# A change to a kernel

A Trainium2 kernel in Tile for eight cores. Each change is traced through the code before it is run; then its result is given, and at the end why.

## The inputs

The reference program's inputs, by name, type and shape, before any split over the cores:

~~~text
x: bfloat16 [8, 512, 32, 32]
L0_conv_gn_w: bfloat16 [512]
L0_conv_gn_b: bfloat16 [512]
L0_conv_qkv_w: bfloat16 [1536, 512]
L0_conv_qkv_b: bfloat16 [1536]
L0_conv_proj_w: bfloat16 [512, 512]
L0_conv_proj_b: bfloat16 [512]
L1_conv_gn_w: bfloat16 [512]
L1_conv_gn_b: bfloat16 [512]
L1_conv_wq: bfloat16 [512, 512]
L1_conv_bq: bfloat16 [512]
L1_conv_wk: bfloat16 [512, 512]
L1_conv_bk: bfloat16 [512]
L1_conv_wv: bfloat16 [512, 512]
L1_conv_bv: bfloat16 [512]
L1_conv_wp: bfloat16 [512, 512]
L1_conv_bp: bfloat16 [512]
~~~

## The kernel

This version passes the check below. Parts that the changes do not touch are left out, as marked.

~~~python
# ... lines 1 to 3 stand in the diff
import concourse.bass as bass
from concourse.replica_groups import get_cc_xor_peer_info
from concourse.kernels.custom_comms.mesh import tile_mesh_allgather_device
F32 = mybir.dt.float32
BF16 = mybir.dt.bfloat16
I32 = mybir.dt.int32
I16 = mybir.dt.int16
ALU = mybir.AluOpType
ACTF = mybir.ActivationFunctionType
AX = mybir.AxisListType
EN = mybir.EngineType
G8 = [list(range(8))]
# ... lines 16 to 18 left out
BLK = 256
NB = 4
BLOCKS = [256] * 4
SENDS = [(b, (c, c + 1)) for b in range(3) for c in (0, 2)] + [(3, (c,)) for c in range(4)]
UNITS = [(j, n0, w) for j in range(4) for n0, w in ((0, 384), (384, 384), (768, 256))]
# ... lines 24 to 31 left out
class Consts:
    pass
def setup_consts(tc, pool):
    nc = tc.nc
# ... lines 36 to 65 stand in the diff
    nc.gpsimd.memset(K.e0[0:1, :], 1.0)
def gather_stats(tc, sp, st, n, tag):
    allst = sp.tile([128, 8, 2 * n], F32, name=f"allst{tag}")
    tile_mesh_allgather_device(tc, allst[:], st[:], "R p f -> S p R f", replica_groups=G8)
    return allst
def quant_params(tc, K, sp, ps, allst, n, tag):
# ... lines 72 to 74 left out
    nc.vector.tensor_reduce(red[:], allst[:].rearrange("p r f -> p f r"), axis=AX.X, op=ALU.max)
    pt = ps.tile([128, 512], F32, name="pt", tag="ps")
    nc.tensor.transpose(pt[0:w, 0:128], red[:], K.idf)
    gm = sp.tile([w, 1], F32, name=f"gm{tag}")
    nc.vector.tensor_reduce(gm[:], pt[0:w, 0:128], axis=AX.X, op=ALU.max)
    yield
    gmb = sp.tile([w, 128], F32, name=f"gmb{tag}")
    nc.vector.tensor_scalar(gmb[:], K.onesf[0:w, :], gm[:, 0:1], None, op0=ALU.mult)
    pb = ps.tile([128, 512], F32, name="pb", tag="ps")
    if n == 2:
        rhs = K.sel[0:4, :]
    else:
        rhs = K.sel1[0:2, :]
# ... lines 88 to 168 left out
def body_safe(tc, ins, outs, K):
    safe = True
    nc = tc.nc
    PX = "s" if safe else "f"
    out = outs[0]
    PSUM = bass.MemoryType.PSUM
    big = tc.tile_pool(name=PX + "persist", bufs=1)
    with big as pp, tc.tile_pool(name=PX + "psc", bufs=2, space=PSUM) as psc, tc.tile_pool(
        name=PX + "ps", bufs=4, space=PSUM
    ) as ps:
        x1 = [pp.tile([128, 1024], F32, name=f"x1_{t}") for t in range(4)]
        fold = pp.tile([128, 8, 8, 64], BF16, name="fold")
# ... lines 181 to 184 left out
        with tc.tile_pool(name=PX + "p1", bufs=1) as p1:
# ... lines 186 to 189 left out
            wn = [p1.tile([128, 4, 512], BF16, name=f"wn{i}") for i in range(3)]
            wv_ = ins["L0_conv_qkv_w"].rearrange("(j h t c) k -> t h c j k", h=2, t=3, c=64)
            for i in range(3):
                for h2 in range(2):
                    eng = nc.scalar if i == 0 else nc.sync
# ... lines 195 to 209 left out
            for i, r in enumerate(rows):
                dst = vec[i * 4 : i * 4 + 4, :]
                if len(r.shape) == 3:
                    dst = dst.rearrange("p (h c) -> p h c", h=2)
# ... lines 214 to 221 left out
            w1q = p1.tile([128, 4, 512], BF16, name="w1q")
            nc.sync.dma_start(out=w1q[:], in_=ins["L1_conv_wq"].rearrange("(t p) c -> p t c", p=128))
            w1v = p1.tile([128, 4, 512], BF16, name="w1v")
            nc.sync.dma_start(out=w1v[:], in_=ins["L1_conv_wv"].rearrange("(t p) c -> p t c", p=128))
            w1k = p1.tile([128, 4, 64], BF16, name="w1k")
# ... lines 227 to 233 left out
            bvec = p1.tile([128, 8], BF16, name="bvec")
# ... lines 235 to 244 left out
            gsc, gbi = group_affine(tc, K, sm, ps, mv, gw, gb, "0")
# ... lines 246 to 253 left out
            wT = [p1.tile([128, 4, 512], BF16, name=f"wT{i}") for i in range(3)]
            pT = p1.tile([128, 4, 512], BF16, name="pT")
            def transpose_w(dst, src, k, eng):
                pw = ps.tile([128, 512], BF16, name="pw", tag="ps")
                for j in range(4):
                    nc.tensor.transpose(pw[:, j * 128 : (j + 1) * 128], src[:, j, k * 128 : (k + 1) * 128], K.idb[:])
                if eng == "act":
                    nc.scalar.copy(dst[:, k, :], pw[:])
                else:
                    nc.vector.tensor_copy(dst[:, k, :], pw[:])
# ... lines 264 to 266 left out
            raw = [[p1.tile([128, 1024], BF16, name=f"raw{i}_{j}") for j in range(4)] for i in range(2)]
            st = sm.tile([128, 4], F32, name="stqk")
            for i in range(2):
                mx = p1.tile([128, 1024], BF16, name=f"mx{i}")
                mn = p1.tile([128, 1024], BF16, name=f"mn{i}")
                cb = (cqb, ckb)[i]
# ... lines 273 to 304 left out
            vmx = p1.tile([128, 512], BF16, name="vmx")
            vmn = p1.tile([128, 512], BF16, name="vmn")
# ... lines 307 to 326 left out
            with tc.tile_pool(name=PX + "y", bufs=2) as yp:
# ... lines 328 to 354 left out
                w1pT = p1.tile([128, 4, 64], BF16, name="w1pT")
# ... lines 356 to 359 left out
                fmine = p1.tile([128, 8, 64], BF16, name="fmine")
                fbm = p1.tile([1, 2, 64], BF16, name="fbm")
                pf = ps.tile([128, 512], F32, name="pf", tag="ps")
# ... lines 363 to 374 left out
                pf2 = ps.tile([128, 512], F32, name="pf2", tag="ps")
# ... lines 376 to 389 left out
                fbp = p1.tile([128, 2, 64], BF16, name="fbp")
                fbg = p1.tile([128, 2, 8, 64], BF16, name="fbg")
# ... lines 392 to 409 left out
            with tc.tile_pool(name=PX + "att", bufs=2) as ap:
# ... lines 411 to 426 left out
                def scores_safe(u, c):
# ... lines 428 to 430 left out
                    h2, tt = divmod(c, 4)
# ... lines 432 to 455 left out
                def av_chunk(u, c):
                    j, n = divmod(u, 2)
                    h2, tt = divmod(c, 4)
                    hd = 2 * j + h2
                    if tt == 0:
                        av[u, h2] = ps.tile([128, 4, 65], F32, name="av", tag="ps")
# ... lines 462 to 514 left out
        with tc.tile_pool(name=PX + "l1", bufs=1) as lp, tc.tile_pool(name=PX + "l1b", bufs=2) as lb:
# ... lines 516 to 540 left out
            vp = lp.tile([128, 8, 512], BF16, name="vp")
# ... lines 542 to 556 left out
            P1 = {}
            rinv = {}
            fl = lp.tile([128, 2 * NB + 2], F32, name="fl")
            def l1_scores(b):
                P1[b] = lb.tile([128, 8, BLK], BF16, name="P1", tag="P1")
                n0 = b * BLK
# ... lines 563 to 576 left out
                else:
                    for nt in range(BLK // 128):
                        nn = n0 + nt * 128
# ... lines 580 to 603 left out
            def l1_out(b):
                n0 = b * BLK
                ri, f4 = rinv[b]
                pz = ps.tile([128, 512], F32, name="pz", tag="ps")
                nc.tensor.matmul(pz[:, 0:BLK], lhsT=K.onesb[:], rhs=f4[:, 0], start=True, stop=True)
                nc.vector.reciprocal(ri[:], pz[:, 0:BLK])
                ot = lb.tile([128, 4, BLK], BF16, name="ot", tag="ot")
                for cc2 in range(2):
                    po = ps.tile([128, 2, BLK], F32, name="po", tag="ps")
                    for c in range(2):
                        ct = cc2 * 2 + c
                        for m in range(8):
                            nc.tensor.matmul(
                                po[:, c, :], lhsT=vp[:, m, ct * 128 : (ct + 1) * 128], rhs=P1[b][:, m], start=m == 0, stop=m == 7
                            )
                    tmp = lb.tile([128, 2, BLK], F32, name="tmp", tag="tmp")
                    nc.vector.tensor_tensor(tmp[:], po[:], ri[:].unsqueeze(1).broadcast_to([128, 2, BLK]), op=ALU.mult)
                    for c in range(2):
                        ct = cc2 * 2 + c
                        nc.gpsimd.tensor_tensor(ot[:, ct], tmp[:, c], x1[ct][:, n0 : n0 + BLK], op=ALU.add)
                if not safe:
                    nc.vector.tensor_reduce(fl[:, 2 * b : 2 * b + 1], ri[:], axis=AX.X, op=ALU.max)
                    nc.vector.tensor_reduce(fl[:, 2 * b + 1 : 2 * b + 2], ri[:], axis=AX.X, op=ALU.min)
                return ot
            orr = out.rearrange("b c h w -> b c (h w)").rearrange("b (t p) n -> p b t n", p=128)
            if safe:
                for b in range(NB):
                    l1_scores(b)
                    ot = l1_out(b)
                    tile_mesh_allgather_device(tc, recv[b][:], ot[:], "R p t n -> S p R t n", replica_groups=G8)
                    for t in range(4):
                        nc.sync.dma_start(out=orr[:, :, t, b * BLK : (b + 1) * BLK], in_=recv[b][:, :, t, :])
def body_fast(tc, ins, outs, K):
    nc = tc.nc
    out = outs[0]
    PSUM = bass.MemoryType.PSUM
    with tc.manual_schedule(engines={EN.PE, EN.Activation, EN.DVE}), tc.tile_pool(name="persist", bufs=1) as pp, tc.tile_pool(
        name="psc", bufs=2, space=PSUM
    ) as psc:
        x1 = [pp.tile([128, 1024], F32, name=f"x1_{t}") for t in range(4)]
        fold = pp.tile([128, 8, 8, 64], BF16, name="fold")
        colsG = pp.tile([128, 8], F32, name="colsG")
        colsA = pp.tile([128, 8], F32, name="colsA")
        colsB = pp.tile([128, 24], F32, name="colsB")
        fcol = pp.tile([128, 8], F32, name="fcol")
        st2 = pp.tile([128, 3, 4, 2], F32, name="st2")
        rall = pp.tile([128, 64], F32, name="rall")
# ... lines 651 to 654 left out
        warm = pp.tile([128, 512], BF16, name="warm")
        nc.vector.memset(warm[:], 0.0)
        def warm_pe(n):
# ... lines 658 to 664 stand in the diff
            kp = [p1.tile([128, 1024], BF16, name=f"kp{hd}") for hd in range(8)]
            va = p1.tile([128, 8, 8, 65], BF16, name="va")
            pT = p1.tile([128, 4, 512], BF16, name="pT")
            fmine = p1.tile([128, 8, 64], BF16, name="fmine")
            fbp = p1.tile([128, 2, 64], BF16, name="fbp")
            fbg = p1.tile([128, 2, 8, 64], BF16, name="fbg")
            def quant1(y, src, inv, eng="dve"):
                if eng == "act":
                    nc.scalar.activation(y, src, ACTF.Copy, scale=inv)
                else:
# ... lines 675 to 681 stand in the diff
                    nc.sync.dma_start(out=xt[t][:], in_=xr[t * 128 : (t + 1) * 128, :])
                wn = [p0.tile([128, 4, 512], BF16, name=f"wn{i}") for i in range(3)]
                wv_ = ins["L0_conv_qkv_w"].rearrange("(j h t c) k -> t h c j k", h=2, t=3, c=64)
                vecG = p0.tile([8, 128], BF16, name="vecG")
                vecA = p0.tile([8, 128], BF16, name="vecA")
                vecB = p0.tile([24, 128], BF16, name="vecB")
                qb = ins["L0_conv_qkv_b"].rearrange("(j h t c) -> t j h c", h=2, t=3, c=64)
                def load_rows(dst, i, r):
                    d = dst[i * 4 : i * 4 + 4, :]
                    if len(r.shape) == 3:
                        d = d.rearrange("p (h c) -> p h c", h=2)
                    nc.gpsimd.dma_start(out=d, in_=r)
                def row4(name):
# ... lines 695 to 701 stand in the diff
                    ["L0_conv_proj_b", "L1_conv_gn_w", "L1_conv_gn_b", "L1_conv_bq", "L1_conv_bv", "L1_conv_bp"]
                ):
                    load_rows(vecB, i, row4(nm))
                vbc = p0.tile([128, 512], BF16, name="vbc")
                nc.gpsimd.dma_start(
                    out=vbc[:].rearrange("p (j h c) -> p (j h) c", h=2, c=64),
                    in_=qb[2].rearrange("j h c -> (j h) c").unsqueeze(0).broadcast_to([128, 8, 64]),
                )
# ... lines 710 to 715 stand in the diff
                nc.sync.dma_start(out=w1k[:], in_=ins["L1_conv_wk"].rearrange("(t p) c -> p t c", p=128))
                w1p = p0.tile([64, 512], BF16, name="w1p")
                nc.sync.dma_start(out=w1p[:], in_=ins["L1_conv_wp"][:, :])
                w1v = p0.tile([128, 4, 512], BF16, name="w1v")
                nc.sync.dma_start(out=w1v[:], in_=ins["L1_conv_wv"].rearrange("(t p) c -> p t c", p=128))
                pwn = p0.tile([128, 4, 512], BF16, name="pwn")
                nc.sync.dma_start(out=pwn[:], in_=ins["L0_conv_proj_w"].rearrange("(t p) c -> p t c", p=128))
                for hd in range(8):
                    z = 64 - (hd % 2) * 64
                    nc.gpsimd.memset(kp[hd][z : z + 64, :], 0.0)
# ... lines 726 to 739 stand in the diff
                    return pv
                mv = pp.tile([128, 4, 2], F32, name="mv")
                junk = p0.tile([128, 1024], BF16, name="junk0")
                for t in (0, 2, 3):
                    bs = p0.tile([128, 2, 6], F32, name=f"bs{t}")
# ... lines 745 to 747 left out
                    nc.vector.scalar_tensor_tensor(mv[:, t, 1:2], mv[:, t, 0:1], mv[:, t, 0:1], mv[:, t, 1:2], op0=ALU.mult, op1=ALU.add)
                nc.scalar.activation(junk[:], xt[1][:], ACTF.Identity, scale=1.0 / 1024.0, accum_out=mv[:, 1, 0:1])
                nc.scalar.activation(junk[:], xt[1][:], ACTF.Square, scale=1.0 / 32.0, accum_out=mv[:, 1, 1:2])
                warm_pe(12)
                pv = transpose_vec(vecG, 8)
                nc.scalar.copy(colsG[:], pv[:, 0:8])
                transpose_w(wT[1], wn[1], 0)
# ... lines 755 to 772 stand in the diff
                        nc.vector.tensor_tensor(mx[:, 0:w], mx[:, 0:w], mx[:, w : 2 * w], op=ALU.max)
                        nc.vector.tensor_tensor(mn[:, 0:w], mn[:, 0:w], mn[:, w : 2 * w], op=ALU.min)
                    nc.vector.tensor_reduce(cx, mx[:, 0:w], axis=AX.X, op=ALU.max)
                    nc.vector.tensor_reduce(cn, mn[:, 0:w], axis=AX.X, op=ALU.min, negate=True)
                def project_qk(i, between):
                    mx = p0.tile([128, 1024], BF16, name="mx", tag="mx")
# ... lines 779 to 786 stand in the diff
                                nc.tensor.matmul(
                                    pq[:, sl], lhsT=wT[i][:, k, j * 128 : (j + 1) * 128], rhs=h[k][:, sl], start=k == 0, stop=k == 3
                                )
                        nc.scalar.activation(r[:], pq[:], ACTF.Identity, bias=cb[:, j : j + 1])
# ... lines 791 to 793 left out
                        if j == 1:
                            nc.vector.tensor_tensor(mx[:], raw[i][0][:], r[:], op=ALU.max)
                            nc.vector.tensor_tensor(mn[:], raw[i][0][:], r[:], op=ALU.min)
                        else:
                            nc.vector.tensor_tensor(mx[:, 0:512], r[:, 0:512], r[:, 512:1024], op=ALU.max)
                            nc.vector.tensor_tensor(mn[:, 0:512], r[:, 0:512], r[:, 512:1024], op=ALU.min)
                        minmax_tree(mx, mn, 1024 if j == 1 else 512, stp[:, i, j - 1 : j], stp[:, 2 + i, j - 1 : j])
                vmx = p0.tile([128, 1024], BF16, name="vmx")
                vmn = p0.tile([128, 1024], BF16, name="vmn")
                vv = vraw[:].rearrange("p (a b) c -> p a (b c)", b=2)
                pqv = {}
                def project_v(s2, bias_on_pe, halves=(0, 1)):
                    if 0 in halves:
                        pqv[s2] = psc.tile([128, 1024], F32, name="pq", tag="sc")
                    pq = pqv[s2]
                    for b in halves:
                        s = 2 * s2 + b
                        sl = slice(b * 512, b * 512 + 512)
                        for k in range(4):
                            nc.tensor.matmul(
                                pq[:, sl], lhsT=h[k][:, s * 128 : (s + 1) * 128], rhs=wT[2][:, k, :], start=k == 0, stop=k == 3 and not bias_on_pe
                            )
                        if bias_on_pe:
                            nc.tensor.matmul(pq[:, sl], lhsT=K.e0[:], rhs=vbc[:], start=False, stop=True)
                    if 1 not in halves:
                        return
                    if bias_on_pe:
                        nc.scalar.copy(vv[:, s2], pq[:])
                    else:
                        nc.vector.tensor_tensor(
                            vv[:, s2].rearrange("p (b c) -> p b c", b=2),
                            pq[:].rearrange("p (b c) -> p b c", b=2),
                            vbc[:].unsqueeze(1).broadcast_to([128, 2, 512]),
                            op=ALU.add,
                        )
                def v_minmax(s2):
                    if s2 == 1:
                        nc.vector.tensor_tensor(vmx[:], vv[:, 0], vv[:, 1], op=ALU.max)
                        nc.vector.tensor_tensor(vmn[:], vv[:, 0], vv[:, 1], op=ALU.min)
                    else:
                        nc.vector.tensor_tensor(vmx[:], vmx[:], vv[:, s2], op=ALU.max)
                        nc.vector.tensor_tensor(vmn[:], vmn[:], vv[:, s2], op=ALU.min)
                project_qk(1, lambda j: transpose_w(wT[2], wn[2], j))
                pvb = transpose_vec(vecB, 24)
                nc.scalar.copy(colsB[:], pvb[:, 0:24])
                bvec = p0.tile([128, 8], BF16, name="bvec")
                nc.scalar.copy(bvec[:], pvb[:, 12:20])
                for t in range(4):
                    nc.gpsimd.tensor_scalar(x1[t][:], xt[t][:], cpb[:, t : t + 1], None, op0=ALU.add)
                for s2 in range(2):
                    project_v(s2, False)
                    transpose_w(wT[0], wn[0], 2 * s2)
                    transpose_w(wT[0], wn[0], 2 * s2 + 1)
                v_minmax(1)
                w1pT = p0.tile([128, 4, 64], BF16, name="w1pT")
                def more_transposes(j):
# ... lines 850 to 853 left out
                    if j == 2:
                        pp_ = ps.tile([128, 512], BF16, name="pp_", tag="ps")
                        for d in range(4):
                            nc.tensor.transpose(pp_[:, d * 64 : (d + 1) * 64], w1p[:, d * 128 : (d + 1) * 128], K.idb[0:64, 0:64])
                        nc.scalar.copy(w1pT[:].rearrange("p a b -> p (a b)"), pp_[:, 0:256])
                project_qk(0, more_transposes)
# ... lines 860 to 923 stand in the diff
                aT = {}
                def scores(i):
                    (j, n0, w), s = STEPS[i]
                    pq = psc.tile([128, 2, 512], F32, name="pq", tag="sc")
                    for h2 in range(2):
                        nc.tensor.matmul(
                            pq[:, h2, 0:w],
                            lhsT=kp[2 * j + h2][:, s * 128 : (s + 1) * 128],
                            rhs=q[j][:, n0 : n0 + w],
# ... lines 933 to 935 left out
                    PT[i] = rp.tile([128, 2, 384], BF16, name="PT", tag="PT")
                    nc.scalar.activation(PT[i][:, :, 0:w], pq[:, :, 0:w], ACTF.Exp, scale=ereg)
                def av_step(i):
                    (j, n0, w), s = STEPS[i]
# ... lines 940 to 946 stand in the diff
                                av[u][:, tt * 2 + h2, :],
                                lhsT=PT[i][:, h2, tt * 128 : (tt + 1) * 128],
                                rhs=va[:, s, 2 * j + h2, :],
                                start=s == 0 and tt == 0 and h2 == 0,
# ... lines 951 to 953 left out
                    if s == 7:
                        asb[u] = ap.tile([128, 6, 64], BF16, name="asb", tag="asb")
                        m = 2 * nt
                        r0 = j * 16 + n0 // 64
                        rr = rall[:, r0 : r0 + m]
                        a = av[u]
                        nc.vector.reciprocal(rr, a[:, 0:m, 64])
                        nc.vector.tensor_tensor(asb[u][:, 0:m, :], a[:, 0:m, 0:64], rr.unsqueeze(2).broadcast_to([128, m, 64]), op=ALU.mult)
                def proj_t(u):
                    w = UNITS[u][2]
                    pt = pm.tile([128, 512], BF16, name="pta", tag="pm")
                    for tt in range(w // 128):
                        nc.tensor.transpose(
                            pt[:, tt * 128 : (tt + 1) * 128], asb[u][:, 2 * tt : 2 * tt + 2].rearrange("p h c -> p (h c)"), K.idb[:]
                        )
                    aT[u] = ap.tile([128, 384], BF16, name="aT", tag="aT")
                    nc.vector.tensor_scalar(aT[u][:, 0:w], pt[:, 0:w], sv[:, 0:1], None, op0=ALU.mult)
                def proj_o(u, o):
                    j, n0, w = UNITS[u]
                    pj = pm.tile([128, 512], F32, name="pj", tag="pm")
                    nc.tensor.matmul(pj[:, 0:w], lhsT=pT[:, j, o * 128 : (o + 1) * 128], rhs=aT[u][:, 0:w], start=True, stop=True)
                    xs = x1[o][:, n0 : n0 + w]
                    if j < 3:
                        nc.vector.tensor_tensor(xs, pj[:, 0:w], xs, op=ALU.add)
                    else:
                        nc.vector.scalar_tensor_tensor(xs, pj[:, 0:w], 1.0, xs, op0=ALU.mult, op1=ALU.add, accum_out=st2[:, u - 9, o, 0:1])
                def squares(u, o):
                    j, n0, w = UNITS[u]
                    jk = ap.tile([128, 384], BF16, name="junk", tag="junk")
                    nc.scalar.activation(jk[:, 0:w], x1[o][:, n0 : n0 + w], ACTF.Square, accum_out=st2[:, u - 9, o, 1:2])
                def v_quant(s2):
                    yv = ap.tile([128, 1024], I16, name="yv", tag="yv")
                    quant1(yv[:], vv[:, s2], iv[:, 0:1])
                    quant2(
                        va[:, 2 * s2 : 2 * s2 + 2, :, 0:64].rearrange("p a h c -> p (a h) c"),
# ... lines 989 to 994 stand in the diff
                        for c in range(4):
                            nc.tensor.matmul(
                                pc[:, kind * 4 + c : kind * 4 + c + 1],
                                lhsT=fbg[0:1, kind, 2 * c : 2 * c + 2, :].rearrange("p r f -> p (r f)"),
# ... lines 999 to 1004 left out
                class TagPool:
                    def tile(self, *a, **k):
                        k["tag"] = "pm"
                        return pm.tile(*a, **k)
                qv = quant_params(tc, K, pp, TagPool(), allv, 1, "v")
                nav = 0
                todo = {}
# ... lines 1012 to 1028 stand in the diff
                        if nav % 8 == 0:
                            u = nav // 8 - 1
                            todo[i + 2] = ("t", u)
                            for o in range(4):
# ... lines 1033 to 1045 left out
                warm_pe(3)
                proj_t(11)
                warm_pe(2)
# ... lines 1049 to 1051 left out
        with tc.tile_pool(name="l1", bufs=1) as lp, tc.tile_pool(name="l1b", bufs=2) as lb, tc.tile_pool(
            name="ps1", bufs=4, space=PSUM
        ) as ps:
            warm_pe(4)
            ga = group_affine_fast(
# ... lines 1057 to 1065 left out
            for n in range(2):
                sl = slice(n * 512, n * 512 + 512)
# ... lines 1068 to 1088 left out
            vp = lp.tile([128, 8, 512], BF16, name="vp")
# ... lines 1090 to 1104 left out
            P1 = {}
            F4 = {}
            fl = lp.tile([128, 2 * NB + 2], F32, name="fl")
            MB = max(BLOCKS)
            def l1_scores(b):
                w = BLOCKS[b]
                n0 = starts[b]
                P1[b] = lb.tile([128, 8, MB], BF16, name="P1", tag="P1")
                per = min(1024 // w, 8)
                for mq in range(8 // per):
                    pq = psc.tile([128, 1024], F32, name="pq", tag="sc")
                    pqv = pq[:, 0 : per * w].rearrange("p (m w) -> p m w", w=w)
                    for mm in range(per):
                        m = mq * per + mm
                        for k in range(4):
                            nc.tensor.matmul(
                                pqv[:, mm, :],
                                lhsT=h1[k][:, m * 128 : (m + 1) * 128],
                                rhs=g[k][:, n0 : n0 + w],
# ... lines 1124 to 1126 left out
                    nc.scalar.activation(P1[b][:, mq * per : mq * per + per, 0:w], pqv, ACTF.Exp, scale=SC1)
                f4 = lb.tile([128, 4, MB], BF16, name="f4", tag="f4")
                F4[b] = f4
                nc.vector.tensor_tensor(f4[:, :, 0:w], P1[b][:, 0:4, 0:w], P1[b][:, 4:8, 0:w], op=ALU.add)
                nc.vector.tensor_tensor(f4[:, 0:2, 0:w], f4[:, 0:2, 0:w], f4[:, 2:4, 0:w], op=ALU.add)
                nc.vector.tensor_tensor(f4[:, 0, 0:w], f4[:, 0, 0:w], f4[:, 1, 0:w], op=ALU.add)
            def l1_norm(b):
                w = BLOCKS[b]
                pz = ps.tile([128, 512], F32, name="pz", tag="ps")
                nc.tensor.matmul(pz[:, 0:w], lhsT=K.onesb[:], rhs=F4[b][:, 0, 0:w], start=True, stop=True)
                ri = lb.tile([128, MB], F32, name="rinv", tag="rinv")
                nc.scalar.activation(ri[:, 0:w], pz[:, 0:w], ACTF.Ln)
# ... lines 1139 to 1165 stand in the diff
            with tc.collective(replica_groups=G8, shared_outs=[r[:] for r in recv] + [gall[:]], sems=len(SENDS) + 1) as cc:
                cc.wait_entry_barrier(synchronizes=[r[:] for r in recv])
                def send(i, ot):
                    b, cts = SENDS[i]
                    w = BLOCKS[b]
                    n0 = starts[b]
                    c0, c1 = cts[0], cts[-1] + 1
                    for arm in tc.SwitchCoreId([EN.Pool, EN.SP], n=512):
                        r = arm.logical % 8
                        if r:
                            p = get_cc_xor_peer_info(arm.logical, r, node_id_4=arm.node_id_4)
                            cc.remote_dma(
                                recv[i][:, r],
                                ot[:],
                                remote_sem=cc.sems[i],
                                pid=p.peer_pid,
                                routing_id=p.peer_routing_id,
                                dma_engine_mask=p.peer_dma_mask,
                            )
                        else:
                            inc = sum(
                                bin(get_cc_xor_peer_info(arm.logical + z, z, node_id_4=arm.node_id_4).peer_dma_mask).count("1")
                                for z in range(1, 8)
                            )
                            nc.sync.dma_start(out=orr[:, 0, c0:c1, n0 : n0 + w], in_=ot[:])
                            cc.wait_inc(cc.sems[i], inc, acquire=[recv[i][:]])
                            for c in range(c0, c1):
# ... lines 1193 to 1199 stand in the diff
                    nc.vector.tensor_reduce(fl[:, 2 * b + 1 : 2 * b + 2], RI[b][:, 0:w], axis=AX.X, op=ALU.min)
                l1_v(0)
                l1_scores(0)
                for m in range(1, 8):
                    l1_v(m)
                out_part(0)
                l1_scores(1)
                out_part(1)
                window(0)
                out_part(2)
                l1_scores(2)
                out_part(3)
                window(1)
                out_part(4)
# ... lines 1214 to 1231 stand in the diff
            nc.tensor.matmul(pfl[0:1, 0:8], lhsT=K.onesf[:, 0:1], rhs=gall[:].rearrange("p r f -> p (r f)"), start=True, stop=True)
            fsum = lp.tile([1, 1], F32, name="fsum")
            nc.vector.tensor_reduce(fsum[:], pfl[0:1, 0:8], axis=AX.X, op=ALU.add)
            flag = pp.tile([1, 1], I32, name="flag")
# ... lines 1236 to 1238 left out
def kernel(tc, ins, outs):
    with tc.tile_pool(name="consts", bufs=1) as cp:
        K = setup_consts(tc, cp)
# ... lines 1242 to 1244 left out
~~~

## The check

Each version is built for the chip and then run in the instruction-level simulator with its race detector on. The run must end, and the outputs must be finite and agree with the reference within bounds. A version can fail by a data race, a semaphore race, a deadlock, NaN or inf, wrong values, a read of memory that it has not written, or a refusal by the build. The simulator fills memory that was never written with NaN and refuses most reads of bytes that still belong to an earlier tile. Tile gives a tile its slot at its first write; tiles of one tag take their slots in the order in which the code first writes them, while other ready work may be reordered; a deadlock over slots is found when the kernel is built.

## Change 1, to the kernel above

~~~diff
--- before.py
+++ after.py
@@ -1,3 +1,4 @@
+import contextlib
 import ml_dtypes
 import numpy as np
 from concourse import mybir
@@ -36,30 +37,30 @@
     K = Consts()
     idn = np.eye(128, dtype=np.float32)
     grp = np.kron(np.eye(8, dtype=np.float32), np.ones((16, 16), dtype=np.float32)) / 16.0
+    K.tab = pool.tile([128, 256], F32, name="ctab")
+    tab = nc.inline_tensor(np.concatenate([grp, idn], axis=1), name="cst_tab")
+    nc.gpsimd.dma_start(out=K.tab[:], in_=tab[:, :])
+    K.grp = K.tab[:, 0:128]
+    K.idf = K.tab[:, 128:256]
     K.idb = pool.tile([128, 128], BF16, name="idb")
-    tabb = nc.inline_tensor(idn.astype(ml_dtypes.bfloat16), name="cst_idb")
-    nc.gpsimd.dma_start(out=K.idb[:], in_=tabb[:, :])
-    K.tab = pool.tile([128, 390], F32, name="ctab")
-    sel = np.zeros((128, 4), dtype=np.float32)
+    nc.gpsimd.tensor_copy(K.idb[:], K.idf)
+    sel = np.zeros((128, 6), dtype=np.float32)
     for i in range(2):
         sel[i, i] = sel[2 + i, i] = 1.0
         sel[2 + i, 2 + i] = 1.0
-    sel1 = np.zeros((128, 2), dtype=np.float32)
-    sel1[0, 0] = sel1[1, 0] = sel1[1, 1] = 1.0
-    tab = nc.inline_tensor(np.concatenate([grp, idn, sel, sel1, grp / 1024.0], axis=1), name="cst_tab")
-    K.tab_src = tab
-    K.grp = K.tab[:, 0:128]
-    K.idf = K.tab[:, 128:256]
-    K.sel = K.tab[:, 256:260]
-    K.sel1 = K.tab[:, 260:262]
-    K.grp2 = K.tab[:, 262:390]
+    sel[0, 4] = sel[1, 4] = sel[1, 5] = 1.0
+    K.tab2 = pool.tile([128, 134], F32, name="ctab2")
+    K.tab2_src = nc.inline_tensor(np.concatenate([grp / 1024.0, sel], axis=1), name="cst_tab2")
+    K.grp2 = K.tab2[:, 0:128]
+    K.sel = K.tab2[:, 128:132]
+    K.sel1 = K.tab2[:, 132:134]
     K.onesb = pool.tile([128, 128], BF16, name="onesb")
     K.onesf = pool.tile([128, 128], F32, name="onesf")
     K.e0 = pool.tile([128, 128], BF16, name="e0")
     return K
 def fill_consts(tc, K):
     nc = tc.nc
-    nc.gpsimd.dma_start(out=K.tab[:], in_=K.tab_src[:, :])
+    nc.gpsimd.dma_start(out=K.tab2[:], in_=K.tab2_src[:, :])
     nc.gpsimd.memset(K.onesb[:], 1.0)
     nc.gpsimd.memset(K.onesf[:], 1.0)
     nc.gpsimd.memset(K.e0[:], 0.0)
@@ -658,7 +659,7 @@
             pw = psc.tile([128, 1024], F32, name="pwarm", tag="sc")
             for _ in range(n):
                 nc.tensor.matmul(pw[:, 0:512], lhsT=warm[:, 0:128], rhs=warm[:], start=True, stop=True)
-        with tc.tile_pool(name="p1", bufs=1) as p1, tc.tile_pool(name="ring", bufs=14) as rp:
+        with tc.tile_pool(name="p1", bufs=1) as p1, tc.tile_pool(name="ring", bufs=14) as rp, contextlib.ExitStack() as stack:
             raw = [[p1.tile([128, 1024], BF16, name=f"raw{i}_{j}") for j in range(4)] for i in range(2)]
             vraw = p1.tile([128, 8, 512], BF16, name="vraw")
             q = [p1.tile([128, 1024], BF16, name=f"q{j}") for j in range(4)]
@@ -675,7 +676,9 @@
                     nc.vector.tensor_scalar(y, src, inv, None, op0=ALU.mult)
             def quant2(dst, y, hi):
                 nc.vector.tensor_scalar(dst, y, hi, None, op0=ALU.min)
-            with tc.tile_pool(name="p0", bufs=1) as p0, tc.tile_pool(name="ps", bufs=4, space=PSUM) as ps:
+            p0 = stack.enter_context(tc.tile_pool(name="p0", bufs=1))
+            ap = stack.enter_context(tc.tile_pool(name="att", bufs=2))
+            with tc.tile_pool(name="ps", bufs=4, space=PSUM) as ps:
                 xt = [p0.tile([128, 1024], BF16, name=f"xt{t}") for t in range(4)]
                 xr = ins["x"].rearrange("o c h w -> (o c) (h w)")
                 for t in range(4):
@@ -695,7 +698,6 @@
                     return ins[name].rearrange("(a b) -> a b", b=128)
                 load_rows(vecG, 0, row4("L0_conv_gn_w"))
                 load_rows(vecG, 1, row4("L0_conv_gn_b"))
-                fill_consts(tc, K)
                 load_rows(vecA, 0, qb[0])
                 load_rows(vecA, 1, qb[1])
                 for i, nm in enumerate(
@@ -710,6 +712,7 @@
                 for i in (1, 2, 0):
                     for h2 in range(2):
                         nc.sync.dma_start(out=wn[i][h2 * 64 : (h2 + 1) * 64], in_=wv_[i, h2])
+                fill_consts(tc, K)
                 w1q = p0.tile([128, 4, 512], BF16, name="w1q")
                 nc.sync.dma_start(out=w1q[:], in_=ins["L1_conv_wq"].rearrange("(t p) c -> p t c", p=128))
                 w1k = p0.tile([128, 4, 64], BF16, name="w1k")
@@ -726,14 +729,14 @@
                 nc.gpsimd.memset(va[:, :, :, 64:65], 1.0)
                 nc.gpsimd.memset(fbp[:], 0.0)
                 wT = [p0.tile([128, 4, 512], BF16, name=f"wT{i}") for i in range(3)]
-                def transpose_w(dst, src, k, eng="act"):
+                def transpose_w_pe(src, k):
                     pw = ps.tile([128, 512], BF16, name="pw", tag="ps")
                     for j in range(4):
                         nc.tensor.transpose(pw[:, j * 128 : (j + 1) * 128], src[:, j, k * 128 : (k + 1) * 128], K.idb[:])
-                    if eng == "act":
-                        nc.scalar.copy(dst[:, k, :], pw[:])
-                    else:
-                        nc.vector.tensor_copy(dst[:, k, :], pw[:])
+                    return pw
+                def transpose_w(dst, src, k):
+                    pw = transpose_w_pe(src, k)
+                    nc.scalar.copy(dst[:, k, :], pw[:])
                 def transpose_vec(vec, n):
                     pv = ps.tile([128, 512], BF16, name="pv", tag="ps")
                     nc.tensor.transpose(pv[:, 0:n], vec[:], K.idb[0:n, 0:n])
@@ -755,18 +758,20 @@
                 transpose_w(wT[1], wn[1], 1)
                 ga = group_affine_fast(tc, K, pp, ps, [mv[:].rearrange("p t s -> p (t s)")], K.grp, gw, gb, "0")
                 next(ga)
-                transpose_w(wT[1], wn[1], 2)
+                pw2 = transpose_w_pe(wn[1], 2)
+                gsc, gbi = next(ga)
+                nc.scalar.copy(wT[1][:, 2, :], pw2[:])
                 transpose_w(wT[1], wn[1], 3)
+                warm_pe(3)
                 pv = transpose_vec(vecA, 8)
                 nc.scalar.copy(colsA[:], pv[:, 0:8])
-                warm_pe(4)
-                gsc, gbi = next(ga)
                 h = [p0.tile([128, 1024], BF16, name=f"h{t}") for t in range(4)]
                 for n in range(2):
                     for t in range(4):
                         sl = slice(n * 512, n * 512 + 512)
                         nc.vector.tensor_scalar(h[t][:, sl], xt[t][:, sl], gsc[:, t : t + 1], gbi[:, t : t + 1], op0=ALU.mult, op1=ALU.add)
-                stp = pp.tile([128, 4, 3], F32, name="stp")
+                stp = pp.tile([128, 4, 4], F32, name="stp")
+                nc.vector.memset(stp[:, 1:4:2, 3:4], 0.0)
                 def minmax_tree(mx, mn, w, cx, cn):
                     while w > 256:
                         w //= 2
@@ -779,8 +784,22 @@
                     mn = p0.tile([128, 1024], BF16, name="mn", tag="mn")
                     cb = (cqb, ckb)[i]
                     for j in range(4):
+                        r = raw[i][j]
+                        if i == 0 and j == 3:
+                            for n in range(2):
+                                sl = slice(n * 512, n * 512 + 512)
+                                ph = ps.tile([128, 512], F32, name="ph", tag="ps")
+                                for k in range(4):
+                                    nc.tensor.matmul(
+                                        ph[:], lhsT=wT[i][:, k, j * 128 : (j + 1) * 128], rhs=h[k][:, sl], start=k == 0, stop=k == 3
+                                    )
+                                nc.scalar.activation(r[:, sl], ph[:], ACTF.Identity, bias=cb[:, j : j + 1])
+                                a = n * 512
+                                nc.vector.tensor_tensor(mx[:, 0:256], r[:, a : a + 256], r[:, a + 256 : a + 512], op=ALU.max)
+                                nc.vector.tensor_tensor(mn[:, 0:256], r[:, a : a + 256], r[:, a + 256 : a + 512], op=ALU.min)
+                                minmax_tree(mx, mn, 256, stp[:, 0, 2 + n : 3 + n], stp[:, 2, 2 + n : 3 + n])
+                            break
                         pq = psc.tile([128, 1024], F32, name="pq", tag="sc")
-                        r = raw[i][j]
                         for n in range(2):
                             sl = slice(n * 512, n * 512 + 512)
                             for k in range(4):
@@ -860,64 +879,44 @@
                 stqk = pp.tile([128, 4], F32, name="stqk")
                 nc.vector.tensor_reduce(stqk[:], stp[:], axis=AX.X, op=ALU.max)
                 allqk = gather_stats(tc, pp, stqk, 2, "qk")
-                pf = ps.tile([128, 512], F32, name="pf", tag="ps")
-                def fold_part(kind):
-                    L, R = ((w1q, w1k), (w1v, w1pT))[kind]
-                    for c in range(4):
-                        for d in range(4):
-                            nc.tensor.matmul(
-                                pf[:, (kind * 4 + c) * 64 : (kind * 4 + c + 1) * 64],
-                                lhsT=L[:, d, c * 128 : (c + 1) * 128],
-                                rhs=R[:, d, :],
-                                start=d == 0,
-                                stop=d == 3,
-                            )
                 project_v(2, True)
-                fold_part(0)
                 qp = quant_params(tc, K, pp, ps, allqk, 2, "qk")
+                project_v(3, True, (0,))
+                nc.vector.tensor_tensor(vmx[:], vmx[:], vv[:, 2], op=ALU.max)
                 next(qp)
-                fold_part(1)
                 sqk, iqk, hqk = next(qp)
-                def quant_pair(j, act):
-                    yk = p1.tile([128, 1024], I16, name="yk", tag="yk")
-                    yq = p1.tile([128, 1024], I16, name="yq", tag="yq")
-                    quant1(yk[:], raw[1][j][:], iqk[:, 1:2])
-                    quant1(yq[:], raw[0][j][:], iqk[:, 0:1], "act" if act else "dve")
-                    if act:
-                        project_v(3, True)
-                    for h2 in range(2):
+                nc.vector.tensor_tensor(vmn[:], vmn[:], vv[:, 2], op=ALU.min)
+                ya = {}
+                def quant_ops(j):
+                    def y(i):
+                        ya[i, j] = p1.tile([128, 1024], I16, name=f"y{i}", tag=f"y{i}")
+                        quant1(ya[i, j][:], raw[i][j][:], iqk[:, i : i + 1])
+                    def k2(h2, c0=0, c1=1024):
                         sl = slice(h2 * 64, h2 * 64 + 64)
-                        quant2(kp[2 * j + h2][sl, :], yk[sl, :], hqk[sl, 1:2])
-                    quant2(q[j][:], yq[:], hqk[:, 0:1])
+                        quant2(kp[2 * j + h2][sl, c0:c1], ya[1, j][sl, c0:c1], hqk[sl, 1:2])
+                    def q2(c0=0, c1=1024):
+                        quant2(q[j][:, c0:c1], ya[0, j][:, c0:c1], hqk[:, 0:1])
+                    return y, k2, q2
+                y, k2, q2 = quant_ops(0)
+                y(1)
+                ya[0, 0] = p1.tile([128, 1024], I16, name="y0", tag="y0")
+                quant1(ya[0, 0][:], raw[0][0][:], iqk[:, 0:1], "act")
                 escale = pp.tile([128, 1], F32, name="escale")
                 nc.vector.scalar_tensor_tensor(escale[:], sqk[:, 0:1], 0.125, sqk[:, 1:2], op0=ALU.mult, op1=ALU.mult)
-                quant_pair(0, True)
+                project_v(3, True, (1,))
+                k2(0, 0, 384)
+                k2(1, 0, 384)
+                q2(0, 384)
+                k2(0, 384)
+                k2(1, 384)
+                q2(384)
                 ereg = nc.scalar.alloc_register("ereg")
                 nc.scalar.reg_load(ereg, escale[0:1, 0:1].bitcast(I32))
-                nc.scalar.copy(fmine[:].rearrange("p a b -> p (a b)"), pf[:])
-                pf2 = ps.tile([128, 512], F32, name="pf2", tag="ps")
-                for kind in range(2):
-                    R = (w1k, w1pT)[kind]
-                    for d in range(4):
-                        nc.tensor.matmul(
-                            pf2[0:1, kind * 64 : kind * 64 + 64],
-                            lhsT=bvec[:, kind * 4 + d : kind * 4 + d + 1],
-                            rhs=R[:, d, :],
-                            start=d == 0,
-                            stop=d == 3,
-                        )
-                nc.scalar.copy(fbp[0:1].rearrange("p a b -> p (a b)"), pf2[0:1, 0:128])
-                v_minmax(2)
                 v_minmax(3)
                 stv = pp.tile([128, 2], F32, name="stv")
                 minmax_tree(vmx, vmn, 1024, stv[:, 0:1], stv[:, 1:2])
                 allv = gather_stats(tc, pp, stv, 1, "v")
-                tile_mesh_allgather_device(tc, fold[:], fmine[:], "R p k f -> S p k R f", replica_groups=G8)
-                tile_mesh_allgather_device(tc, fbg[:], fbp[:], "R p k f -> S p k R f", replica_groups=G8)
-                quant_pair(1, False)
-            with tc.tile_pool(name="att", bufs=2) as ap, tc.tile_pool(name="pav", bufs=2, space=PSUM) as pav, tc.tile_pool(
-                name="pm", bufs=2, space=PSUM
-            ) as pm:
+            with tc.tile_pool(name="pav", bufs=2, space=PSUM) as pav, tc.tile_pool(name="pm", bufs=2, space=PSUM) as pm:
                 PT = {}
                 av = {}
                 asb = {}
@@ -940,7 +939,7 @@
                     u = i // 8
                     nt = w // 128
                     if s == 0:
-                        av[u] = pav.tile([128, 6, 65], F32, name="av", tag="av")
+                        av[u] = pav.tile([128, 512], F32, name="av", tag="av")[:, 0:390].rearrange("p (m c) -> p m c", c=65)
                     for h2 in range(2):
                         for tt in range(nt):
                             nc.tensor.matmul(
@@ -989,6 +988,38 @@
                         yv[:].rearrange("p (g c) -> p g c", c=64),
                         hv[:, 0:1],
                     )
+                pfs = {}
+                def fold_part(kind, c):
+                    L, R = ((w1q, w1k), (w1v, w1pT))[kind]
+                    if c == 0 and kind == 0:
+                        pfs[0] = pav.tile([128, 512], F32, name="pf", tag="av")
+                    pf = pfs[0]
+                    for d in range(4):
+                        nc.tensor.matmul(
+                            pf[:, (kind * 4 + c) * 64 : (kind * 4 + c + 1) * 64],
+                            lhsT=L[:, d, c * 128 : (c + 1) * 128],
+                            rhs=R[:, d, :],
+                            start=d == 0,
+                            stop=d == 3,
+                        )
+                def fold_bias():
+                    pf2 = pav.tile([128, 512], F32, name="pf2", tag="av")
+                    for kind in range(2):
+                        R = (w1k, w1pT)[kind]
+                        for d in range(4):
+                            nc.tensor.matmul(
+                                pf2[0:1, kind * 64 : kind * 64 + 64],
+                                lhsT=bvec[:, kind * 4 + d : kind * 4 + d + 1],
+                                rhs=R[:, d, :],
+                                start=d == 0,
+                                stop=d == 3,
+                            )
+                    return pf2
+                def fold_send(pf2):
+                    nc.vector.tensor_copy(fmine[:].rearrange("p a b -> p (a b)"), pfs[0][:])
+                    nc.vector.tensor_copy(fbp[0:1].rearrange("p a b -> p (a b)"), pf2[0:1, 0:128])
+                    tile_mesh_allgather_device(tc, fold[:], fmine[:], "R p k f -> S p k R f", replica_groups=G8)
+                    tile_mesh_allgather_device(tc, fbg[:], fbp[:], "R p k f -> S p k R f", replica_groups=G8)
                 def fold_cols():
                     pc = pm.tile([128, 512], F32, name="pc", tag="pm")
                     for kind in range(2):
@@ -1012,17 +1043,26 @@
                 N = len(STEPS)
                 for i in range(N):
                     scores(i)
+                    if i < 4:
+                        fold_part(0, i)
+                    elif i < 8:
+                        fold_part(1, i - 4)
                     if i == 8:
+                        pf2 = fold_bias()
                         next(qv)
                     if i == 9:
                         sv, iv, hv = next(qv)
                         for s2 in range(4):
                             v_quant(s2)
-                    if i in (20, 40):
-                        quant_pair(2 if i == 20 else 3, False)
-                    if i == 30:
+                    if i == 9:
+                        fold_send(pf2)
+                    for j, i0 in ((1, 14), (2, 30), (3, 50)):
+                        if i0 <= i < i0 + 5:
+                            y, k2, q2 = quant_ops(j)
+                            (lambda: y(1), lambda: y(0), lambda: k2(0), lambda: k2(1), q2)[i - i0]()
+                    if i == 44:
                         fold_cols()
-                    want = 0 if i < 12 else min(i - 1, (i - 11) + (i - 11) // 4)
+                    want = 0 if i < 11 else min(i - 1, (i - 10) + (i - 10) // 4)
                     while nav < want:
                         av_step(nav)
                         nav += 1
@@ -1139,27 +1179,26 @@
                 nc.scalar.activation(ri[:, 0:w], ri[:, 0:w], ACTF.Exp, scale=-1.0)
                 RI[b] = ri
             RI = {}
-            def l1_out(b, cts):
+            PO = {}
+            def l1_mm(b, cc2):
+                w = BLOCKS[b]
+                po = PO[b, cc2] = ps.tile([128, 2, 256], F32, name="po", tag="ps")
+                for c, ct in enumerate(cc2):
+                    for m in range(8):
+                        nc.tensor.matmul(
+                            po[:, c, 0:w], lhsT=vp[:, m, ct * 128 : (ct + 1) * 128], rhs=P1[b][:, m, 0:w], start=m == 0, stop=m == 7
+                        )
+            def l1_evac(b, cc2):
                 w = BLOCKS[b]
                 n0 = starts[b]
-                nct = len(cts)
-                ot = lb.tile([128, nct, w], BF16, name="ot", tag=f"ot{nct}", bufs=3)
-                for c0 in range(0, nct, 2):
-                    cc2 = cts[c0 : c0 + 2]
-                    po = ps.tile([128, 2, 256], F32, name="po", tag="ps")
-                    for c, ct in enumerate(cc2):
-                        for m in range(8):
-                            nc.tensor.matmul(
-                                po[:, c, 0:w], lhsT=vp[:, m, ct * 128 : (ct + 1) * 128], rhs=P1[b][:, m, 0:w], start=m == 0, stop=m == 7
-                            )
-                    if b not in RI:
-                        l1_norm(b)
-                    ri = RI[b]
-                    nn = len(cc2)
-                    tmp = lb.tile([128, 2, MB], F32, name="tmp", tag="tmp")
-                    nc.vector.tensor_tensor(tmp[:, 0:nn, 0:w], po[:, 0:nn, 0:w], ri[:, 0:w].unsqueeze(1).broadcast_to([128, nn, w]), op=ALU.mult)
-                    for c, ct in enumerate(cc2):
-                        nc.vector.tensor_tensor(ot[:, c0 + c, :], tmp[:, c, 0:w], x1[ct][:, n0 : n0 + w], op=ALU.add)
+                nn = len(cc2)
+                po = PO[b, cc2]
+                ri = RI[b]
+                ot = lb.tile([128, nn, w], BF16, name="ot", tag=f"ot{nn}", bufs=3)
+                tmp = lb.tile([128, 2, MB], F32, name="tmp", tag="tmp")
+                nc.vector.tensor_tensor(tmp[:, 0:nn, 0:w], po[:, 0:nn, 0:w], ri[:, 0:w].unsqueeze(1).broadcast_to([128, nn, w]), op=ALU.mult)
+                for c, ct in enumerate(cc2):
+                    nc.vector.tensor_tensor(ot[:, c, :], tmp[:, c, 0:w], x1[ct][:, n0 : n0 + w], op=ALU.add)
                 return ot
             orr = out.rearrange("b c h w -> b c (h w)").rearrange("b (t p) n -> p b t n", p=128)
             gall = lp.tile([128, 8, 1], F32, name="gall")
@@ -1193,7 +1232,10 @@
                                 nc.sync.dma_start(out=orr[:, 1:8, c, n0 : n0 + w], in_=recv[i][:, 1:8, c - c0, :])
                 def out_part(i):
                     b, cts = SENDS[i]
-                    send(i, l1_out(b, cts))
+                    l1_mm(b, cts)
+                    if b not in RI:
+                        l1_norm(b)
+                    send(i, l1_evac(b, cts))
                 def window(b):
                     w = BLOCKS[b]
                     nc.vector.tensor_reduce(fl[:, 2 * b : 2 * b + 1], RI[b][:, 0:w], axis=AX.X, op=ALU.max)
@@ -1214,18 +1256,25 @@
                 out_part(5)
                 window(2)
                 l1_scores(3)
-                for i in range(6, len(SENDS)):
-                    out_part(i)
+                l1_mm(3, (0,))
+                l1_mm(3, (1,))
+                l1_norm(3)
+                l1_mm(3, (2,))
+                send(6, l1_evac(3, (0,)))
+                l1_mm(3, (3,))
                 window(3)
+                send(7, l1_evac(3, (1,)))
                 nc.vector.tensor_reduce(fl[:, 2 * NB : 2 * NB + 1], rall[:], axis=AX.X, op=ALU.max)
                 nc.vector.tensor_reduce(fl[:, 2 * NB + 1 : 2 * NB + 2], rall[:], axis=AX.X, op=ALU.min)
                 flp = fl[:].rearrange("p (a b) -> p a b", b=2)
                 mm_ = lp.tile([128, 2], F32, name="mm_")
                 nc.vector.tensor_reduce(mm_[:, 0:1], flp[:, :, 0], axis=AX.X, op=ALU.max)
                 nc.vector.tensor_reduce(mm_[:, 1:2], flp[:, :, 1], axis=AX.X, op=ALU.min)
+                send(8, l1_evac(3, (2,)))
                 nc.vector.tensor_scalar(mm_[:, 0:1], mm_[:, 0:1], R_HI, None, op0=ALU.is_le)
                 good = lp.tile([128, 1], F32, name="good")
                 nc.vector.scalar_tensor_tensor(good[:], mm_[:, 1:2], R_LO, mm_[:, 0:1], op0=ALU.is_ge, op1=ALU.mult)
+                send(9, l1_evac(3, (3,)))
                 cc.remote_dma_broadcast_einops(gall[:], good[:], remote_sem=cc.sems[-1], repeat="R p f -> S p R f")
                 cc.wait_inc(cc.sems[-1], 16, acquire=[gall[:]])
             pfl = ps.tile([128, 512], F32, name="pfl", tag="ps")
~~~

### Trace

1. Hunks in diff order.
   - `contextlib` is imported.
   - Constants: `tab` becomes [128,256] and is loaded in setup. `idb` is copied from `idf` on GpSimd. `tab2` [128,134] is loaded in `fill_consts`.
   - `p0` and `att` move onto an `ExitStack`.
   - `fill_consts` moves below the `wn` loads.
   - `transpose_w` splits and loses `eng`; `next(ga)` moves up; `warm_pe(3)` replaces `warm_pe(4)`.
   - `stp` grows to [128,4,4] with a memset.
   - Query chunk j=3 takes two `ph` tiles from tag "ps", then `break`.
   - `project_v(3)` is split in halves; `quant_pair` becomes `quant_ops` with tags y0/y1.
   - The folds move into the attention loop, on tag "av" of `pav`. `av` becomes a view of a 512-column tile.
   - Step constants change: 8, 9, 14/30/50, 44, and `want`.
   - `l1_out` splits into `l1_mm` and `l1_evac`, and the tail is interleaved.

2. Constants. The concatenation `[grp, idn]` is 256 columns, matching `K.tab[:, 0:128]` and `[:, 128:256]`. `[grp / 1024.0, sel]` is 128+6=134; `K.sel` takes 128:132 and `K.sel1` takes 132:134. The old `sel1` ones at (0,0), (1,0), (1,1) are now `sel[0,4]`, `sel[1,4]`, `sel[1,5]`, the same values. `nc.gpsimd.tensor_copy(K.idb[:], K.idf)` is SBUF to SBUF with 0 and 1, exact in bf16. No PSUM operand is involved.

3. Does anything read `onesf`, `e0`, `sel` or `grp2` before the moved `fill_consts`? Between the old and new places stand only loads. The first printed readers, `project_v(..., True)` through `K.e0` and `quant_params`, come far later in code order. `group_affine_fast` is handed `K.grp`, which setup now loads.

4. Pool lifetimes in SBUF. `w1q`, `w1k`, `w1v`, `w1pT`, `bvec` and `vv` are now read inside the attention loop. The first five are in or fed from `p0`, which the stack keeps open until the `p1` block ends; `vraw` is in `p1`. Bytes per partition:
   - `p1`: raw 16384, vraw 8192, q 8192, kp 16384, va 8320, pT 4096, fmine/fbp/fbg 3328, y0/y1 4096: 68992.
   - ring: 14 × 1536 = 21504.
   - `p0`: xt 8192, wn 12288, wT 12288, h 8192, w1q/w1v/pwn 12288, mx/mn/vmx/vmn 8192, junk 2048, and about 3900 of small tiles: about 67400.
   - `att`: 2 × (768 × 3 + 2048) = 8704.
   - Constants: about 2850.
   - `persist`: x1 16384, fold 8192, warm 1024, and a few KiB.

   The printed sum is near 198000 bytes against about 212992 usable. The `recv` tiles total 64 KiB and could not have lain beside the old `p0` either, so they belong to a later pool. Lines 651 to 654 are unseen; the printed margin is about 14 KiB.

5. PSUM banks. `psc` is 2 × 2 banks, plus `ps` 4: eight. Later `pav` 2 and `pm` 2 replace `ps`. An `av` tile of 512 fp32 is one bank of 2048 bytes; the view uses 390 columns.

6. Group affine. `pw2` stays unread through `next(ga)`. The earlier `pw` tiles have their ACT copies already issued, so `pw2` costs one of four slots. Its reader, `nc.scalar.copy(wT[1][:, 2, :], pw2[:])`, comes before the next `pw` in code. The affine weights are loaded into `vecG`, whose `colsG` copy precedes both `next` calls; `colsA` receives query/key biases.

7. `stp`. For i=1 the slots are j-1 = 0,1,2, and `stp[:, 1:4:2, 3:4]` zeroes rows 1 and 3 at column 3. For i=0, j=1 and j=2 fill columns 0 and 1; the two `ph` trips fill 2 and 3 in rows 0 and 2. All sixteen columns are written before `tensor_reduce(stqk...)`. The added zero only floors a maximum and a negated minimum, which is harmless where the keys span zero. `minmax_tree(mx, mn, 256, ...)` skips its loop and reduces 256 columns.

8. The `break` skips whatever the common tail did for i=0, j=3. The `between` call is in left-out lines; if it follows the activation, `more_transposes(3)` is never called. Its printed branch acts at j == 2, which still runs and fills `w1pT`. Lines 850 to 853 decide whether j=3 had work, such as a column of `pT`; they are unseen, as is any `eng` argument there. No failure can be drawn from the printed lines, but doubt remains.

9. Value halves. `project_v(3, True, (0,))` creates `pqv[3]`, fills bank 0 and returns at `if 1 not in halves`. The second call reuses it for bank 1, then copies both. Each bank has its own start and its own closing `e0` matmul. `vmx` and `vmn` each take `vv[:, 2]` once by hand, then `v_minmax(3)` folds in the last.

10. Quantizing. For j=0, `k2(0, 0, 384)`, `k2(0, 384)` and their h2=1 twins cover columns 0:1024; `q2` does likewise. In the loop, j=1 runs at i=14..18 in order y1, y0, k2, k2, q2, with `ya` shared across the five `quant_ops` calls. Units hold eight steps, three units per j, so scores for j=1 start at 24, j=2 at 48, j=3 at 72. Writes end at 18, 34 and 54. Tags y0/y1 with one buffer are reused only after the earlier DVE reads.

11. Slots of tag "av". First writes are: `pf` at i=0, `pf2` at i=8, `av[0]` at i=11, where `want = min(10, 1+0) = 1`. Does `av[0]` wait on something behind it? `pf` is freed by `tensor_copy(fmine..., pfs[0][:])` at i=9, ahead of it. That DVE copy follows `v_quant`, which needs `allv` and `pm` matmuls from i=8 and 9, not any av step; no cycle forms. All eight `fold_part` calls (i=0..7) precede the copy. Groups in the `pf` bank run one after another, so a `first_mm` clearing the bank's bits loses no data, as the Trainium skill's PSUM page says it clears bits and not data. For `av[u]`, only the first matmul starts, so the others at `s == 0` find clear bits and overwrite.

12. Ring of 14. PT[14] needs av step 0 issued; after i=13 `want` is 3. At i=30, 24 steps are done by i=29 (19 + 4 = 23 and earlier), a lag of at most 11. At i=95 the bound is 94, so no step reads a PT not yet issued.

13. Collectives keep one order on every core: qk, v, fold, fbg. `fold_cols` at i=44 reads `fbg` long after its sending at i=9, under Tile's dependency.

14. Tail. Tag "ps" with four buffers: po(0), po(1), pz, po(2) fill it; po(3) takes the slot of `pz`, since `l1_evac(3, (0,))`, whose inputs include po(0) and `RI[3]`, comes after `pz` is read. `pz` is read by the Ln on ACT. `ot1` has three buffers for four sends, and the fourth waits for send 6's readers, already issued. `window(3)` and the reductions precede `good`. Key `PO[b, cc2]` matches, since `out_part` passes the same tuple to both. Send order 6 to 9, then the flag broadcast, keeps the semaphores in step.

15. Weighing. No certain fault stands in the printed lines. The riskiest new access is the reuse of `pf`'s bank by `av[0]`, closed by the i=9 copy in `fold_send`. The leading doubt is the skipped j=3 tail, which would surface as an unwritten read; the SBUF sum comes after it. The forecast is a pass.

Verdict before the run: it passes the check (chance of passing: 77 in 100).

### Result

The version passed the check.

## Why change 1 passed

A near version deadlocked:

~~~text
concourse.bass_interp.DeadlockException: Deadlock detected!
Tile pt_746 (needed by I-747, InstMatmult from kernel.py::78) is waiting for a slot of tag 'pm' of pool 'pm' (bufs=2); all of that tag's slots are held by pf2_735, pf_662.
If the tiles on a line above must be live at the same time, raise bufs= for their tag or give some of them another tag.
Core 0, ins I-749, InstTensorReduce from kernel.py::80 deadlocked waiting for instruction I-747, InstMatmult from kernel.py::78 to complete in instruction I-749
Core 0, ins I-751, InstMatmult from kernel.py::928 deadlocked waiting for instruction I-747, InstMatmult from kernel.py::78 to start in instruction I-751
[cut]
~~~

From that version to this one:

~~~diff
--- before.py
+++ after.py
@@ -940,5 +940,5 @@
                     nt = w // 128
                     if s == 0:
-                        av[u] = pav.tile([128, 6, 65], F32, name="av", tag="av")
+                        av[u] = pav.tile([128, 512], F32, name="av", tag="av")[:, 0:390].rearrange("p (m c) -> p m c", c=65)
                     for h2 in range(2):
                         for tt in range(nt):
@@ -993,5 +993,5 @@
                     L, R = ((w1q, w1k), (w1v, w1pT))[kind]
                     if c == 0 and kind == 0:
-                        pfs[0] = pm.tile([128, 512], F32, name="pf", tag="pm")
+                        pfs[0] = pav.tile([128, 512], F32, name="pf", tag="av")
                     pf = pfs[0]
                     for d in range(4):
@@ -1004,5 +1004,5 @@
                         )
                 def fold_bias():
-                    pf2 = pm.tile([128, 512], F32, name="pf2", tag="pm")
+                    pf2 = pav.tile([128, 512], F32, name="pf2", tag="av")
                     for kind in range(2):
                         R = (w1k, w1pT)[kind]
@@ -1055,5 +1055,5 @@
                         for s2 in range(4):
                             v_quant(s2)
-                    if i == 13:
+                    if i == 9:
                         fold_send(pf2)
                     for j, i0 in ((1, 14), (2, 30), (3, 50)):
~~~

The easiest place to break was the PSUM slot chain around the value quantisation. `class TagPool` forces both PSUM tiles of the value call of `quant_params`, `pt` and `pb`, into tag `pm`, which has two buffers. At i == 8 the code runs `pf2 = fold_bias()` and then `next(qv)`, whose `pt` feeds a DVE `tensor_reduce`.

In the near version `pf` and `pf2` also had tag `pm`. Their only readers, the copies in `fold_send(pf2)`, came at i == 13. The message shows `pt_746` waiting while `pf2_735, pf_662` hold both slots. I-749, the reduction, waits for I-747, the matmul that writes `pt`. DVE is manually scheduled, so the copies that would free a slot stand behind that reduction: a cycle. I-751, likely the next `scores` matmul, also waits behind I-747.

Here both tiles come from `pav` with `tag="av"`, so `pt` and then `pb` find two `pm` slots. The new neighbour is `av[0]`. Its first write is at i = 11, where `want` is min(10, 1) = 1, and `if i == 9: fold_send(pf2)` has already issued both releasing copies. Those copies need nothing from an `av_step` call. The rule, slots held until the last reader in a fixed engine order, comes from the code and the message.

On a chip. No chip run of this version is shown, and a pass in the simulator leaves that open.

The trace in hindsight. The forecast was right. Step 11 decided it: it counted `pf`, `pf2` and `av[0]` on tag "av" and found the copy at i=9 ahead of i=11. It did not count tag `pm`, where the near version stopped, and of the slot chains step 15 named only the reuse of `pf`'s bank by `av[0]`.

Step 12 is false in "24 steps are done by i=29": 19 + 19 // 4 = 23, as its own bracket says. Up to 12 PT tiles are live just after `scores`, for example at i = 11, still under 14.

Step 1 is wrong to list 8 and 9 among the step constants that change: `if i == 8` and `if i == 9` stood in the loop before, and the change only adds fold work at those steps.

Step 8 rested on left-out lines, and step 4 on an unseen remainder and an inference about `recv`. The pass settles for the simulator that the skipped j=3 tail left no needed bytes unwritten and that space suffices.

To carry over. When a PSUM tile moves into a loop under a small shared tag, list every tile of that tag, including those renamed by a helper such as `TagPool`. Then check that each slot's last reader is not queued behind an instruction that needs the slot.
